# A change to a kernel

A Trainium2 kernel in raw Bass for eight cores. Each change is traced through the code before it is run; then its result is given, and at the end why.

## The inputs

From the reference program:

~~~python
kernel_name = 'mk_adj_resnorm_d1_adj_r2_98479e'
_drawn_inputs = setup_inputs
def setup_inputs(seed: int=0):
    np.random.seed(seed)
    _w = jnp.asarray
    def _rec_inputs():
        import jax
        import jax.numpy as jnp
        _gk = jax.random.key(seed)
        x = 7.22e-05 + 1 * jax.random.normal(jax.random.fold_in(_gk, 1), (128, 64, 256), jnp.float32)
        _a = jax.random.bernoulli(jax.random.fold_in(_gk, 2), 0.125, (64, 64))
        adj = _a.astype(jnp.int32)
        return (x, adj)
    x, adj = _rec_inputs()
    def _L0_gnn_setup():
        import jax, jax.numpy as jnp
        import numpy as np
        LEAKY_ALPHA = 0.01
        NEG_INF = -1000000000.0
        LN_EPS = 1e-05
        def _gat_heads(x, adj, W, a):
            O = W.shape[-1]
            Wh = jnp.einsum('bnf,hfo->bhno', x, W)
            f1 = jnp.einsum('bhno,ho->bhn', Wh, a[:, :O])
            f2 = jnp.einsum('bhno,ho->bhn', Wh, a[:, O:])
            e = f1[:, :, :, None] + f2[:, :, None, :]
            e = jnp.where(e > 0, e, LEAKY_ALPHA * e)
            e = jnp.where(adj[None, None] > 0, e, NEG_INF)
            attn = jax.nn.softmax(e, axis=-1)
            return jnp.einsum('bhnm,bhmo->bhno', attn, Wh)
        key = jax.random.key(seed)
        ks = jax.random.split(key, 10)
        B, N, F_in, F_hid, H, F_out, D_ff = (8, 1024, 256, 256, 4, 256, 256)
        s = 0.05
        return {'enc_inputs': jax.random.normal(ks[0], (B, N, F_in), jnp.float32), 'adj': jax.random.randint(ks[1], (N, N), 0, 2, jnp.int32), 'W_heads': jax.random.normal(ks[2], (H, F_in, F_hid), jnp.float32) * s, 'a_heads': jax.random.normal(ks[3], (H, 2 * F_hid), jnp.float32) * s, 'W_out': jax.random.normal(ks[4], (H * F_hid, F_out), jnp.float32) * s, 'a_out': jax.random.normal(ks[5], (2 * F_out,), jnp.float32) * s, 'w1': jax.random.normal(ks[6], (F_out, D_ff), jnp.float32) * s, 'b1': jnp.zeros((D_ff,), jnp.float32), 'w2': jax.random.normal(ks[7], (D_ff, F_out), jnp.float32) * s, 'b2': jnp.zeros((F_out,), jnp.float32), 'ln_gamma': jnp.ones((F_out,), jnp.float32), 'ln_beta': jnp.zeros((F_out,), jnp.float32)}
    _L0_gnn_all = _L0_gnn_setup()
    _L0_gnn_in = {k: v for k, v in _L0_gnn_all.items() if k in ('W_heads', 'a_heads', 'W_out', 'a_out', 'w1', 'b1', 'w2', 'b2', 'ln_gamma', 'ln_beta')}
    del _L0_gnn_all
    return {'x': x, 'adj': adj, 'L0_gnn_W_heads': _L0_gnn_in['W_heads'], 'L0_gnn_a_heads': _L0_gnn_in['a_heads'], 'L0_gnn_W_out': _L0_gnn_in['W_out'], 'L0_gnn_a_out': _L0_gnn_in['a_out'], 'L0_gnn_w1': _L0_gnn_in['w1'], 'L0_gnn_b1': _L0_gnn_in['b1'], 'L0_gnn_w2': _L0_gnn_in['w2'], 'L0_gnn_b2': _L0_gnn_in['b2'], 'L0_gnn_ln_gamma': _L0_gnn_in['ln_gamma'], 'L0_gnn_ln_beta': _L0_gnn_in['ln_beta']}
def setup_inputs(seed=0):
    import zlib
    import numpy as np
    out = dict(_drawn_inputs(seed))
    spreads = {'L0_gnn_b1': (0.0, 0.1),
     'L0_gnn_b2': (0.0, 0.1),
     'L0_gnn_ln_gamma': (1.0, 0.2),
     'L0_gnn_ln_beta': (0.0, 0.1)}
    factors = {}
    for name, (base, spread) in spreads.items():
        noise = np.random.default_rng([zlib.crc32(name.encode()), seed]).standard_normal(out[name].shape)
        drawn = base * np.exp(spread * noise) if base else spread * noise
        out[name] = jnp.asarray(drawn.astype(out[name].dtype))
    for name, factor in factors.items():
        out[name] = (out[name] * factor).astype(out[name].dtype)
    return out
~~~

## The kernel

This version passes the check below. Parts that the changes do not touch are left out, as marked.

~~~python
from contextlib import ExitStack
import concourse.bass as bass
from concourse import mybir
F32 = mybir.dt.float32
F32R = mybir.dt.float32r
BF16 = mybir.dt.bfloat16
ALU = mybir.AluOpType
ACT = mybir.ActivationFunctionType
X = mybir.AxisListType.X
CORES = 8
P = 128
T = 2
# ... lines 13 to 15 left out
S_STEPS, N_STEPS = 3, 2
UNITS = ((0, 1), (1, 1), (2, 2), (4, 2), (6, 2))
UNIT_BANKS = (6, 4, 5, 6, 6)
POOL_SPREADS, POOL_SHIFTS = (3, 4), (3,)
# ... lines 20 to 27 stand in the diff
    OT = O // P
    KT = HD * OT
    TILES = B * N // P
    ROWS = T * P
    J = T * HD
    WC = O + 2
    assert 2 * N == P and FT == OT == 2 and HD == 4 and TILES == CHUNKS * T and G == T * P // N
    with ExitStack() as ctx:
        def sb(name, shape, dt=F32):
            return ctx.enter_context(nc.sbuf_tensor(name, [P] + shape, dt))[:]
        def sem(name):
# ... lines 39 to 50 stand in the diff
        Wo_hi, Wo_lo = sb("Wo_hi", [KT, WC], F32R), sb("Wo_lo", [KT, WC], F32R)
        w12_sb = sb("w12_sb", [2, OT, O])
        w1_sb, w2_sb = w12_sb[:, 0], w12_sb[:, 1]
        score_w = sb("score_w", [FT, HD * 2])
        place_x = sb("place_x", [B, F])
        x_sb = place_x
        o_full = place_x.rearrange("p b f -> p (b f)")[:, 0:TILES * O].rearrange("p (t o) -> p t o", o=O)
        o_b2 = place_x.rearrange("p b f -> p (b f)")[:, TILES * O:].rearrange("p (t o) -> p t o", o=O)
        place_xT = sb("place_xT", [CHUNKS, FT, ROWS])
# ... lines 60 to 68 stand in the diff
        Wo_raw, wh_all = place_Wo[:, 0:KT * O].rearrange("p (k o) -> p k o", o=O), place_Wo.rearrange("p (t w) -> p t w", w=WC)
        xr = sb("xr", [TILES, O])
        x_hi, x_lo = sb("x_hi", [2, G, F], F32R), sb("x_lo", [2, G, F], F32R)
        f12 = sb("f12", [TILES, HD, 2])
# ... lines 73 to 80 left out
        att2, att2T = sb("att2", [TILES, P]), sb("att2T", [TILES, P])
        spare = sb("spare", [1])
        st1, mv1, ve1, rs1 = sb("st1", [TILES, 6]), sb("mv1", [TILES, 2]), sb("ve1", [TILES]), sb("rs1", [TILES])
        st2, mv2, ve2, rs2 = sb("st2", [TILES, 6]), sb("mv2", [TILES, 2]), sb("ve2", [TILES]), sb("rs2", [TILES])
        half = sb("half", [TILES])
# ... lines 86 to 98 stand in the diff
        f_done, f_out, s_done, sm1, exp1 = (sem(n) for n in ("f_done", "f_out", "s_done", "sm1", "exp1"))
        diag_ready, shifted = ([sem(n + "_v"), sem(n + "_p")] for n in ("diag_ready", "shifted"))
        scaled = sem("scaled")
        pt_done, pt_hi, pt_lo = sem("pt_done"), sem("pt_hi"), sem("pt_lo")
        y_done, y_hi_s, y_lo_s = sem("y_done"), sem("y_hi_s"), sem("y_lo_s")
        h_done, h_exp, h_min, h_elu, h_hi_s, h_lo_s = (sem(n) for n in ("h_done", "h_exp", "h_min", "h_elu", "h_hi_s", "h_lo_s"))
        w_done, w_out = [sem(f"w_done{t}") for t in range(T)], [sem(f"w_out{t}") for t in range(T)]
        diag2_ready, s2_done, exp2, z2_ready, pt2_done, pt2_out = (sem(n) for n in ("diag2_ready", "s2_done", "exp2", "z2_ready", "pt2_done", "pt2_out"))
        sm2, ln1, ln2 = ([sem(f"{n}_{j}") for j in range(len(RUNS))] for n in ("sm2", "ln1", "ln2"))
        o_done, o_exp, o_min, o_elu, ob_done, ot_done, ot_out = (sem(n) for n in ("o_done", "o_exp", "o_min", "o_elu", "ob_done", "ot_done", "ot_out"))
        h1_done, h1_relu, ff_done, xb_done, y_ready, stored = (sem(n) for n in ("h1_done", "h1_relu", "ff_done", "xb_done", "y_ready", "stored"))
        inv1_done, inv2_done, nm1 = (sem(n) for n in ("inv1_done", "inv2_done", "nm1"))
# ... lines 111 to 141 left out
        def y_psum(t):
            return ps[:, 2 * t:2 * t + 2].rearrange("p f (h n) -> p (f h) n", n=P)
        block = ctx.enter_context(nc.Block())
        @block.sync
# ... lines 146 to 174 stand in the diff
                sp.wait_ge(y_ready, j + 1)
                sp.dma_start(out[:, run_tiles(j)], xr[:, run_tiles(j)]).then_inc(stored, 16)
            sp.wait_ge(stored, 16 * len(RUNS))
        @block.gpsimd
        def _(pool):
# ... lines 180 to 184 left out
            def w_low(h):
                pool.wait_ge(wsplit_hi, h + 1)
                g_.tensor_sub(W_lo[:, h], W_raw[:, h], W_hi[:, h].bitcast(F32)).then_inc(wsplit_lo, 1)
            def wo_low(i):
                pool.wait_ge(wosplit_hi, i + 1)
                k = slice(i * OT, (i + 1) * OT)
                g_.tensor_sub(Wo_lo[:, k, 0:O], Wo_raw[:, k], Wo_hi[:, k, 0:O].bitcast(F32)).then_inc(wosplit_lo, 1)
# ... lines 192 to 195 left out
            def x_low(c):
                pool.wait_ge(xsplit_hi, split_count(c))
                if c >= 2:
                    pool.wait_ge(y_done, FT * T * (c - 1))
                g_.tensor_sub(x_lo[:, c % 2], x_sb[:, c * G:(c + 1) * G], x_hi[:, c % 2].bitcast(F32)).then_inc(xsplit_lo, 1)
            def spread_late_f2(u):
                pool.wait_ge(f_out, min(UNITS[u][0] // T + 1, len(TERM_COPIES)))
                pool.wait_ge(s_done, u - 1)
                g_.tensor_mul(*spread_operands(u)).then_inc(diag_ready[1], 1)
# ... lines 205 to 208 left out
            def h_low(c, h):
                pool.wait_ge(h_hi_s, HD * c + h + 1)
                if c:
                    for t in range(T):
                        pool.wait_ge(w_done[t], c)
                g_.tensor_sub(h_lo[:, h], h_full[:, h], h_hi[:, h].bitcast(F32)).then_inc(h_lo_s, 1)
            def add_b2(j):
# ... lines 216 to 219 left out
                pool.wait_ge(xsplit_lo, split_count(CHUNKS // 2 + (r.stop - 1) * O // (G * F)))
                g_.tensor_add(o_b2[:, r], o_full[:, r], b2_sb.unsqueeze(1).broadcast_to([P, RUNS[j][1], O])).then_inc(ob_done, 1)
            def add_beta():
                pool.wait_ge(s_xr, 16)
                g_.tensor_add(xr, xr, beta_sb.unsqueeze(1).broadcast_to([P, TILES, O])).then_inc(xb_done, 1)
            def inverse_1(j):
                pool.wait_ge(ln1[j], 4)
                r = run_tiles(j)
                g_.tensor_tensor(rs1[:, r], ve1[:, r], half[:, r], ALU.pow).then_inc(inv1_done, 1)
            def inverse_2(j):
                pool.wait_ge(ln2[j], 3)
                r = run_tiles(j)
                g_.tensor_tensor(rs2[:, r], ve2[:, r], half[:, r], ALU.pow).then_inc(inv2_done, 1)
            w_low(0)
            w_low(1)
# ... lines 235 to 269 stand in the diff
            add_b2(2)
# ... lines 271 to 278 stand in the diff
            inverse_2(3)
            inverse_2(4)
        @block.scalar
        def _(act):
# ... lines 283 to 285 left out
            def w_high(h):
                act.wait_ge(s_w[h], 16)
                copy(W_hi[:, h], W_raw[:, h]).then_inc(wsplit_hi, 1)
            def wo_high(i):
                if i == 0:
                    act.wait_ge(s_wo, 16)
# ... lines 292 to 298 stand in the diff
                b = slice(2 * t, 2 * t + 2)
                copy(x_hi[:, 0, b], x_sb[:, b]).then_inc(xsplit_hi, 1)
            def x_high(c):
                act.wait_ge(s_x[c], 16)
                if c >= 2:
                    act.wait_ge(y_done, FT * T * (c - 1))
                copy(x_hi[:, c % 2], x_sb[:, c * G:(c + 1) * G]).then_inc(xsplit_hi, 1)
            def exp_1(u):
                act.wait_ge(*count_of(u, POOL_SHIFTS, shifted))
                e = heads_of(e1_all, u)
                s_.activation(e, e, ACT.Exp).then_inc(exp1, 1)
            def pt_high(u):
# ... lines 311 to 324 left out
            def h_exps(c, h):
                act.wait_ge(h_done, HD * c + h + 1)
                if c:
                    act.wait_ge(h_lo_s, HD * (c - 1) + h + 1)
                s_.activation(h_full[:, h], ps[:, h], ACT.Exp).then_inc(h_exp, 1)
            def h_ramp(c, h):
                act.wait_ge(h_exp, HD * c + h + 1)
                s_.activation(h_full[:, h], h_full[:, h], ACT.Relu, bias=ones[:, 0:1], scale=-1.0).then_inc(h_min, 1)
            def h_high(c, h):
                act.wait_ge(h_elu, HD * c + h + 1)
                if c:
                    for t in range(T):
                        act.wait_ge(w_done[t], c)
                copy(h_hi[:, h], h_full[:, h]).then_inc(h_hi_s, 1)
            def w_copy(c, t):
                act.wait_ge(w_done[t], c + 1)
                if c == 0:
                    act.wait_ge(wosplit_lo, HD)
                copy(wh_all[:, c * T + t], ps[:, 4 + t, 0:WC]).then_inc(w_out[t], 1)
            def exp_2(j):
# ... lines 345 to 351 left out
            def pt2_copy(j):
                act.wait_ge(pt2_done, j + 1)
                copy(att2T[:, run_tiles(j)].rearrange("p t n -> p (t n)"), ps[:, RUN_BANKS[j], 0:RUNS[j][1] * P]).then_inc(pt2_out, 1)
            def o_exps(j):
# ... lines 356 to 361 left out
            def ot_copy(j):
                act.wait_ge(ot_done, j + 1)
                copy(oT[:, run_tiles(j)].rearrange("p t i n -> p (t i n)"), ps[:, RUN_BANKS[j], 0:RUNS[j][1] * O]).then_inc(ot_out, 1)
            def relu(j):
                act.wait_ge(h1_done, j + 1)
                n = RUNS[j][1] * P
                for ft in range(FT):
# ... lines 369 to 488 stand in the diff
        @block.vector
        def _(dve):
            v_ = nc.vector
            def setup():
                v_.memset(block_ones, 0.0).then_inc(s_const_v, 1)
# ... lines 494 to 496 left out
                v_.memset(block_ones[0:N, 0:N], 1.0)
                v_.memset(block_ones[N:P, N:P], 1.0).then_inc(s_const_v, 1)
                dve.wait_ge(s_const, 2)
                v_.tensor_copy(ident_b, ident)
# ... lines 501 to 507 stand in the diff
            def score_weights_v(h):
                dve.wait_ge(s_w[h], 16)
                dve.wait_ge(arow_done, h + 1)
                if h:
                    dve.wait_ge(scorew_out, h)
                for ft in range(FT):
                    for w in range(2):
                        last = v_.tensor_tensor_reduce(out=diag[:, ft, w * O:(w + 1) * O], in0=W_raw[:, h, ft], in1=ps[:, h, w * O:(w + 1) * O],
# ... lines 516 to 525 stand in the diff
                              Wo_hi[:, :, O:WC].bitcast(F32)).then_inc(wocols_lo, 1)
            def f_copy(part):
                c, k = TERM_COPIES[part]
                dve.wait_ge(f_done, c + k)
                v_.tensor_copy(f12[:, c * T:(c + k) * T].rearrange("p t h w -> p (t h w)"),
                               ps[:, TERM_BANKS[c], TERM_COLS[c]:TERM_COLS[c] + k * T * HD * 2]).then_inc(f_out, 1)
            def spread_f2(u):
                dve.wait_ge(f_out, min(UNITS[u][0] // T + 1, len(TERM_COPIES)))
                if u >= 2:
                    dve.wait_ge(s_done, u - 1)
                v_.tensor_mul(*spread_operands(u)).then_inc(diag_ready[0], 1)
            def scores_1(u):
                k, e = UNITS[u][1] * HD, heads_of(e1_all, u)
                psum = ps[:, UNIT_BANKS[u], 0:k * N].rearrange("p (j m) -> p j m", m=N)
                dve.wait_ge(s_done, u + 1)
                v_.tensor_add(e, psum, f_of(u, 0).unsqueeze(2).broadcast_to([P, k, N])).then_inc(sm1, 1)
            def shift_1(u):
# ... lines 543 to 550 left out
            def softmax_1(u):
# ... lines 552 to 558 left out
            def pt_low(u):
                for odd in range(2):
                    dve.wait_ge(pt_hi, 2 * u + odd + 1)
                    v_.tensor_sub(att_part(u, 1, odd), att_psum(u, odd), att_part(u, 0, odd).bitcast(F32)).then_inc(pt_lo, 1)
# ... lines 563 to 569 left out
            def h_finish(c, h):
                dve.wait_ge(h_min, HD * c + h + 1)
                v_.scalar_tensor_tensor(h_full[:, h], h_full[:, h], -1.0, ps[:, h], ALU.mult, ALU.max).then_inc(h_elu, 1)
# ... lines 573 to 594 left out
            def o_finish(j):
# ... lines 596 to 599 left out
                for i, t in enumerate(range(r.start, r.stop)):
                    last = v_.scalar_tensor_tensor(o_full[:, t], ps[:, RUN_BANKS[j], i * O:(i + 1) * O], rz2[:, t:t + 1], o_full[:, t],
# ... lines 602 to 630 left out
            def gamma_1(j):
                r = run_tiles(j)
                dve.wait_ge(ln1[j], 4)
                for t in range(r.start, r.stop):
                    last = v_.scalar_tensor_tensor(z_all[:, t], ffn_sum(j)(t), mv1[:, t, 0:1], gamma_sb, ALU.subtract, ALU.mult)
                last.then_inc(ln1[j], 1)
            def residual_1(j):
# ... lines 638 to 641 left out
                for t in range(r.start, r.stop):
                    last = v_.scalar_tensor_tensor(xr[:, t], z_all[:, t], rs1[:, t:t + 1], xr[:, t], ALU.mult, ALU.add)
                last.then_inc(ln1[j], 1)
            def stats_2(j):
                dve.wait_ge(ln1[j], 6)
                statistics(j, ln2[j], 0, lambda t: xr[:, t], st2, mv2, ve2)
            def norm_2(j):
                r = run_tiles(j)
                dve.wait_ge(inv2_done, j + 1)
                for t in range(r.start, r.stop):
                    last = v_.tensor_scalar(xr[:, t], xr[:, t], mv2[:, t, 0:1], rs2[:, t:t + 1], ALU.subtract, ALU.mult)
                last.then_inc(y_ready, 1)
            setup()
# ... lines 655 to 753 stand in the diff
            gamma_1(4)
# ... lines 755 to 760 stand in the diff
        def _(pe):
            mm = nc.tensor.matmul
            def three(place, pairs, first=True, last=True):
                n = len(pairs)
                for i, ((a_hi, a_lo), (b_hi, b_lo)) in enumerate(pairs):
                    mm(place, a_hi, b_hi, start=first and i == 0, stop=False)
                    mm(place, a_hi, b_lo, start=False, stop=False)
                    ins = mm(place, a_lo, b_hi, start=False, stop=last and i == n - 1)
                return ins
# ... lines 770 to 791 stand in the diff
                    for ft in range(FT):
# ... lines 793 to 806 stand in the diff
                    pe.wait_ge(s_const_v, 3)
                    pe.wait_ge(s_mask, 1)
                if unit_before(u) is not None:
                    pe.wait_ge(pt_lo, 2 * (unit_before(u) + 1))
# ... lines 811 to 813 left out
                mm(place, block_ones, diag[:, u % 2, 0:place.shape[1]], start=False, stop=True).then_inc(s_done, 1)
            def att_transpose(u):
                pe.wait_ge(scaled, u + 1)
                att = heads_of(e1_all, u).rearrange("p (k h) m -> p k (h m)", h=2)
                for k in range(att.shape[1]):
                    ins = nc.tensor.transpose(ps[:, UNIT_BANKS[u], k * P:(k + 1) * P], att[:, k], ident)
                ins.then_inc(pt_done, 1)
            def attend(c, t, ft):
# ... lines 822 to 825 left out
                for b in range(2):
                    n = slice(b * N, (b + 1) * N)
                    place = ps[:, 2 * t + ft].rearrange("p (h n) -> p h n", n=P)[:, :, n]
                    for i, xs in enumerate((x_hi, x_lo)):
                        ins = mm(place, xs[:, c % 2, 2 * t + b, ft * P:(ft + 1) * P], att1T[:, (c * T + t) % (2 * T), :, n], start=i == 0, stop=i == 1)
                ins.then_inc(y_done, 1)
            def head(c, h):
# ... lines 833 to 836 left out
                for ot in range(OT):
                    o = slice(ot * P, (ot + 1) * P)
                    ins = three(ps[:, h, ot * ROWS:(ot + 1) * ROWS],
# ... lines 840 to 869 left out
            def att2_transpose(j):
                r = run_tiles(j)
                pe.wait_ge(exp2, j + 1)
                for i, t in enumerate(range(r.start, r.stop)):
                    ins = nc.tensor.transpose(ps[:, RUN_BANKS[j], i * P:(i + 1) * P], att2[:, t], ident)
                ins.then_inc(pt2_done, 1)
            def attend_2(j):
                r = run_tiles(j)
                pe.wait_ge(pt2_out, j + 1)
                for i, t in enumerate(range(r.start, r.stop)):
                    ins = mm(ps[:, RUN_BANKS[j], i * O:(i + 1) * O], att2T[:, t], wh_all[:, t, 0:O], start=True, stop=True)
                ins.then_inc(o_done, 1)
            def out_transpose(j):
                r = run_tiles(j)
                pe.wait_ge(o_elu, j + 1)
                for i, t in enumerate(range(r.start, r.stop)):
                    for ot in range(OT):
                        k = i * O + ot * P
                        ins = nc.tensor.transpose(ps[:, RUN_BANKS[j], k:k + P], o_full[:, t, ot * P:(ot + 1) * P], ident)
                ins.then_inc(ot_done, 1)
            def ffn_in(j):
# ... lines 891 to 894 left out
                for ft in range(FT):
                    for ot in range(OT):
                        ins = mm(ps[:, RUN_BANKS[j], ft * n:(ft + 1) * n], w1_sb[:, ot, ft * P:(ft + 1) * P], oT[:, r, ot],
                                 start=ot == 0, stop=ot == OT - 1)
                ins.then_inc(h1_done, 1)
            def ffn_add(j):
                pe.wait_ge(ob_done, j + 1)
                pe.wait_ge(h1_relu, j + 1)
                mm(ps[:, RUN_BANKS[j], 0:O], ident, o_b2[:, RUNS[j][0]], start=True, stop=False)
            def ffn_out(j):
                r = run_tiles(j)
                pe.wait_ge(h1_relu, j + 1)
                for i, t in enumerate(range(r.start, r.stop)):
                    for ft in range(FT):
                        ins = mm(ps[:, RUN_BANKS[j], i * O:(i + 1) * O], h1[:, t, ft], w2_sb[:, ft], start=ft == 0 and not SUM_ON_PE[j],
                                 stop=ft == FT - 1)
                ins.then_inc(ff_done, 1)
            def keep_warm(n):
# ... lines 913 to 1029 stand in the diff
def kernel(**inputs):
    import numpy as _np
    import concourse.bacc as _bacc
    from concourse import mybir as _mybir
    from concourse.bass_utils import run_bass_kernel_spmd as _run
    def laid(a):
        return _np.ascontiguousarray(a)
    g = {k.replace("L0_gnn_", ""): _np.asarray(a) for k, a in inputs.items()}
    x, W, W_out = g["x"], g["W_heads"], g["W_out"]
    B, N, F = x.shape
    share = B // CORES
    tiles = share * N // P
# ... lines 1042 to 1059 stand in the diff
    for c in range(CORES):
        own = x[c * share:(c + 1) * share]
        rows = own.reshape(tiles, P, F)
        per_core.append(dict(
            in_x_nodes=laid(_np.concatenate([own.reshape(tiles // T, -1, N, F).transpose(0, 2, 1, 3)] * 2, axis=1)),
            in_x_cols=laid(rows.reshape(tiles // T, T * P, FT, P).transpose(0, 3, 2, 1)),
# ... lines 1066 to 1072 stand in the diff
        args.append(nc.dram_tensor("in_" + name, a.shape, _mybir.dt.from_np(a.dtype), kind="ExternalInput").ap())
    args.append(nc.dram_tensor("out_0", (P, tiles, F), _mybir.dt.float32, kind="ExternalOutput").ap())
    build(nc, *args)
    results = _run(nc, per_core, core_ids=list(range(CORES))).results
    return _np.concatenate([results[c]["out_0"].transpose(1, 0, 2).reshape(share, N, F) for c in range(CORES)], axis=0)
~~~

## The check

Each version is built for the chip and then run in the instruction-level simulator with its race detector on. The run must end, and the outputs must be finite and agree with the reference within bounds. A version can fail by a data race, a semaphore race, a deadlock, NaN or inf, wrong values, a read of memory that it has not written, or a refusal by the build. The simulator fills memory that was never written with NaN and refuses most reads of bytes that still belong to an earlier tile.

## Change 1, to the kernel above

~~~diff
--- before.py
+++ after.py
@@ -20,8 +20,7 @@
 RUNS = ((0, 2), (2, 2), (4, 2), (6, 1), (7, 1))
 RUN_BANKS = (7, 7, 6, 0, 7)
 SUM_ON_PE = (False, False, False, True, True)
-VH = 2
-def build(nc, x_nodes, x_cols, x_rows, adj2, W, W_t, W_out, W_out_t, w12, small, a_row, rows3, out):
+def build(nc, x_nodes, x_cols, x_rows, table, W, W_out, W_out_t, w12, a_row, rows3, out):
     CHUNKS, N2, G, F = x_nodes.shape
     HD, _, FT, O = W.shape
     N, B = N2 // 2, CHUNKS * G
@@ -39,12 +38,12 @@
             return ctx.enter_context(nc.semaphore(name))
         ident, ident_b, ident64 = sb("ident", [P]), sb("ident_b", [P], BF16), sb("ident64", [N])
         block_ones, ones = sb("block_ones", [P]), sb("ones", [1])
-        adj_sb, mask64, mask_b = sb("adj_sb", [N], mybir.dt.int32), sb("mask64", [N]), sb("mask_b", [J, N], BF16)
-        small_sb = sb("small_sb", [HD * OT * 2 + OT * 2 + FT])
-        a_sb = small_sb[:, 0:HD * OT * 2].rearrange("p (h i w) -> p h i w", h=HD, i=OT)
-        ao_sb = small_sb[:, HD * OT * 2:HD * OT * 2 + OT * 2].rearrange("p (i w) -> p i w", i=OT)
-        b1_sb = small_sb[:, HD * OT * 2 + OT * 2:]
-        a_row_sb = sb("a_row_sb", [VH, 2, O])[0:1]
+        mask64, mask_b = sb("mask64", [N]), sb("mask_b", [J, N], BF16)
+        table_sb = sb("table_sb", [N + OT * 2 + FT], mybir.dt.int32)
+        adj_sb, small_sb = table_sb[:, 0:N], table_sb[:, N:].bitcast(F32)
+        ao_sb = small_sb[:, 0:OT * 2].rearrange("p (i w) -> p i w", i=OT)
+        b1_sb = small_sb[:, OT * 2:]
+        a_row_sb = sb("a_row_sb", [HD, 2, O])[0:1]
         rows3_sb = sb("rows3_sb", [3, O])
         b2_sb, gamma_sb, beta_sb = rows3_sb[:, 0], rows3_sb[:, 1], rows3_sb[:, 2]
         W_hi, W_lo = sb("W_hi", [HD, FT, O], F32R), sb("W_lo", [HD, FT, O], F32R)
@@ -60,9 +59,7 @@
         xT, oT = place_xT, place_xT.rearrange("p c f r -> p (c f r)").rearrange("p (t i n) -> p t i n", i=OT, n=P)
         place_W = sb("place_W", [HD, FT, O])
         W_raw, h1 = place_W, place_W.rearrange("p h f o -> p (h f o)").rearrange("p (t i n) -> p t i n", i=FT, n=P)
-        place_Wt = sb("place_Wt", [TILES * HD * N])
-        Wt_sb = place_Wt[:, 0:(HD - VH) * OT * F].rearrange("p (h i f) -> p h i f", i=OT, f=F)
-        e1_all = place_Wt.rearrange("p (j m) -> p j m", m=N)
+        e1_all = sb("e1_all", [TILES * HD, N])
         place_Wot = sb("place_Wot", [OT, KT * P])
         Wot_sb, z_all = place_Wot, place_Wot.rearrange("p i k -> p (i k)").rearrange("p (t o) -> p t o", o=O)
         place_Wo = sb("place_Wo", [KT * WC])
@@ -86,13 +83,12 @@
         ps = ctx.enter_context(nc.psum_tensor("ps", [P, 8, 512], F32))[:]
         BOOT, WO_COLS = 7, 64
         TERM_BANKS, TERM_COLS, TERM_COPIES = (7, 5, 7, 7), (0, 0, 128, 144), ((0, 1), (1, 1), (2, 2))
-        s_small, s_arow, s_adj, s_rows3, s_wot, s_wo, s_w12, s_xr = (sem("load_" + n) for n in ("small", "a_row", "adj", "rows3", "wot", "wo", "w12", "xr"))
-        s_wt = [sem(f"load_wt{i}") for i in range(HD - VH)]
+        s_table, s_arow, s_rows3, s_wot, s_wo, s_w12, s_xr = (sem("load_" + n) for n in ("table", "a_row", "rows3", "wot", "wo", "w12", "xr"))
         s_w = [sem(f"load_w{i}") for i in range(HD)]
         s_xt = [sem(f"load_xt{c}") for c in range(CHUNKS)]
         s_x = [sem(f"load_x{c}") for c in range(CHUNKS)]
         s_const, s_const_v, s_mask = sem("const"), sem("const_v"), sem("mask")
-        arow_done, scorew_done, scorew_out = sem("arow_done"), sem("scorew_done"), sem("scorew_out")
+        arow_done, scorew_out = sem("arow_done"), sem("scorew_out")
         wocols_done, wocols_hi, wocols_lo = sem("wocols_done"), sem("wocols_hi"), sem("wocols_lo")
         wsplit_hi, wsplit_lo, wosplit_hi, wosplit_lo = sem("wsplit_hi"), sem("wsplit_lo"), sem("wosplit_hi"), sem("wosplit_lo")
         xsplit_hi, xsplit_lo = sem("xsplit_hi"), sem("xsplit_lo")
@@ -146,29 +142,25 @@
         def _(sp):
             def load_w(h):
                 sp.dma_start(W_raw[:, h], W[h]).then_inc(s_w[h], 16)
-            def load_wt(h):
-                sp.dma_start(Wt_sb[:, h], W_t[h]).then_inc(s_wt[h], 16)
             def load_xt(c):
                 sp.dma_start(xT[:, c], x_cols[c]).then_inc(s_xt[c], 16)
             def load_x(c):
                 sp.dma_start(x_sb[:, c * G:(c + 1) * G], x_nodes[c]).then_inc(s_x[c], 16)
             load_w(0)
-            load_wt(0)
             load_w(1)
-            load_wt(1)
             load_xt(0)
+            load_x(0)
             load_xt(1)
+            load_w(2)
+            load_w(3)
             sp.dma_start(Wot_sb, W_out_t).then_inc(s_wot, 16)
-            load_x(0)
+            sp.dma_start(Wo_raw, W_out).then_inc(s_wo, 16)
+            load_x(1)
+            load_xt(2)
             load_xt(3)
-            load_w(2)
-            load_xt(2)
-            load_x(1)
-            load_w(3)
-            sp.dma_start(Wo_raw, W_out).then_inc(s_wo, 16)
             load_x(2)
+            sp.dma_start(w12_sb, w12).then_inc(s_w12, 16)
             sp.dma_start(rows3_sb, rows3).then_inc(s_rows3, 16)
-            sp.dma_start(w12_sb, w12).then_inc(s_w12, 16)
             load_x(3)
             sp.dma_start(xr, x_rows).then_inc(s_xr, 16)
             for j in range(len(RUNS)):
@@ -235,35 +227,35 @@
             x_low_first(0)
             x_low_first(1)
             w_low(2)
+            w_low(3)
+            x_low(1)
             spread_late_f2(3)
-            x_low(1)
-            w_low(3)
+            spread_late_f2(4)
+            wo_low(0)
+            wo_low(1)
+            wo_low(2)
+            wo_low(3)
             h_low(0, 0)
-            wo_low(0)
+            h_low(0, 1)
             less_max(3)
-            wo_low(1)
-            h_low(0, 1)
-            wo_low(2)
             h_low(0, 2)
-            wo_low(3)
             h_low(0, 3)
-            spread_late_f2(4)
+            add_beta()
             x_low(2)
+            x_low(3)
             h_low(1, 0)
             h_low(1, 1)
             h_low(1, 2)
             h_low(1, 3)
-            x_low(3)
-            add_beta()
             add_b2(0)
             h_low(2, 0)
             h_low(2, 1)
             h_low(2, 2)
+            h_low(2, 3)
             inverse_1(0)
-            h_low(2, 3)
+            inverse_2(0)
             add_b2(1)
             h_low(3, 0)
-            inverse_2(0)
             h_low(3, 1)
             h_low(3, 2)
             h_low(3, 3)
@@ -271,8 +263,8 @@
             inverse_1(1)
             inverse_2(1)
             add_b2(3)
+            inverse_1(2)
             add_b2(4)
-            inverse_1(2)
             inverse_2(2)
             inverse_1(3)
             inverse_1(4)
@@ -292,7 +284,7 @@
                 k = slice(i * OT, (i + 1) * OT)
                 copy(Wo_hi[:, k, 0:O], Wo_raw[:, k]).then_inc(wosplit_hi, 1)
             def wo_columns_high():
-                act.wait_ge(wocols_done, 1)
+                act.wait_ge(wocols_done, KT)
                 copy(Wo_hi[:, :, O:WC], ps[:, BOOT, WO_COLS:WO_COLS + KT * 2].rearrange("p (k w) -> p k w", w=2)).then_inc(wocols_hi, 1)
             def x_high_first(t):
                 act.wait_ge(s_x[0], 16)
@@ -369,120 +361,119 @@
                     last = s_.activation(h1[:, run_tiles(j), ft], ps[:, RUN_BANKS[j], ft * n:(ft + 1) * n], ACT.Relu, bias=b1_sb[:, ft:ft + 1])
                 last.then_inc(h1_relu, 1)
             act.dma_start(a_row_sb, a_row).then_inc(s_arow, 16)
-            act.dma_start(adj_sb, adj2).then_inc(s_adj, 16)
-            act.dma_start(small_sb, small).then_inc(s_small, 16)
+            act.dma_start(table_sb, table).then_inc(s_table, 16)
             w_high(0)
             w_high(1)
+            x_high_first(0)
+            x_high_first(1)
             exp_1(0)
             exp_1(1)
-            x_high_first(0)
-            x_high_first(1)
-            wo_columns_high()
+            w_high(2)
             pt_high(0)
+            w_high(3)
             pt_high(1)
-            w_high(2)
             first_y_high(0, 0)
             first_y_high(0, 1)
             first_y_high(1, 0)
             first_y_high(1, 1)
+            wo_columns_high()
+            exp_1(2)
+            wo_high(0)
+            wo_high(1)
             x_high(1)
+            wo_high(2)
+            wo_high(3)
             h_exps(0, 0)
             h_ramp(0, 0)
-            exp_1(2)
-            w_high(3)
             h_exps(0, 1)
+            h_ramp(0, 1)
             h_high(0, 0)
-            h_ramp(0, 1)
+            pt_high(2)
+            h_high(0, 1)
             h_exps(0, 2)
-            wo_high(0)
-            wo_high(1)
+            h_exps(0, 3)
             h_ramp(0, 2)
-            h_high(0, 1)
-            pt_high(2)
-            h_exps(0, 3)
             h_ramp(0, 3)
+            h_high(0, 2)
             exp_1(3)
-            wo_high(2)
-            wo_high(3)
-            h_high(0, 2)
+            h_high(0, 3)
             y_high(1, 0)
             y_high(1, 1)
-            h_high(0, 3)
+            x_high(2)
+            x_high(3)
+            w_copy(0, 0)
+            w_copy(0, 1)
             pt_high(3)
-            x_high(2)
             h_exps(1, 0)
             h_ramp(1, 0)
             h_exps(1, 1)
-            w_copy(0, 1)
             h_ramp(1, 1)
-            w_copy(0, 0)
+            exp_2(0)
             h_high(1, 0)
+            h_exps(1, 2)
             h_high(1, 1)
-            x_high(3)
-            h_exps(1, 2)
             h_ramp(1, 2)
-            exp_2(0)
+            pt2_copy(0)
             h_exps(1, 3)
             h_ramp(1, 3)
+            h_high(1, 2)
             exp_1(4)
-            h_high(1, 2)
-            pt2_copy(0)
             h_high(1, 3)
             y_high(2, 0)
             y_high(2, 1)
             o_exps(0)
+            w_copy(1, 1)
+            pt_high(4)
+            w_copy(1, 0)
             h_exps(2, 0)
-            w_copy(1, 0)
+            h_ramp(2, 0)
             ot_copy(0)
-            pt_high(4)
-            h_ramp(2, 0)
             h_exps(2, 1)
-            w_copy(1, 1)
             h_ramp(2, 1)
+            h_exps(2, 2)
+            h_ramp(2, 2)
+            relu(0)
             h_high(2, 0)
-            h_exps(2, 2)
-            relu(0)
-            h_high(2, 1)
-            h_ramp(2, 2)
             h_exps(2, 3)
             h_ramp(2, 3)
+            h_high(2, 1)
             h_high(2, 2)
             h_high(2, 3)
             y_high(3, 0)
             y_high(3, 1)
             exp_2(1)
+            w_copy(2, 1)
             pt2_copy(1)
             w_copy(2, 0)
-            w_copy(2, 1)
+            o_exps(1)
             h_exps(3, 0)
             h_ramp(3, 0)
-            o_exps(1)
+            h_exps(3, 1)
+            ot_copy(1)
+            h_high(3, 0)
             exp_2(2)
-            h_exps(3, 1)
+            h_exps(3, 2)
             h_ramp(3, 1)
-            h_high(3, 0)
-            h_exps(3, 2)
-            ot_copy(1)
+            pt2_copy(2)
             h_ramp(3, 2)
             h_high(3, 1)
-            pt2_copy(2)
             h_exps(3, 3)
             h_high(3, 2)
+            h_ramp(3, 3)
             relu(1)
-            h_ramp(3, 3)
             o_exps(2)
             h_high(3, 3)
             w_copy(3, 0)
+            ot_copy(2)
             w_copy(3, 1)
-            ot_copy(2)
             exp_2(3)
-            exp_2(4)
             pt2_copy(3)
-            pt2_copy(4)
             relu(2)
             o_exps(3)
+            exp_2(4)
+            pt2_copy(4)
+            ot_copy(3)
             o_exps(4)
-            ot_copy(3)
             relu(3)
             ot_copy(4)
             relu(4)
@@ -501,7 +492,7 @@
                 v_.tensor_add(ident64, ident[:, 0:N], ident[:, N:P]).then_inc(s_const_v, 1)
                 v_.memset(att2, 0.0)
             def mask():
-                dve.wait_ge(s_adj, 16)
+                dve.wait_ge(s_table, 16)
                 v_.tensor_scalar(mask64, adj_sb, 0.0, BIG, ALU.is_gt, ALU.mult).then_inc(s_const_v, 1)
                 dve.wait_ge(s_const_v, 4)
                 v_.tensor_scalar(mask_b, mask64.unsqueeze(1).broadcast_to([P, J, N]), -BIG, None, ALU.add).then_inc(s_mask, 1)
@@ -516,10 +507,6 @@
                                                        scale=1.0, scalar=0.0, op0=ALU.mult, op1=ALU.add,
                                                        accum_out=score_w[:, ft, h * 2 + w:h * 2 + w + 1])
                 last.then_inc(scorew_out, 1)
-            def score_w_copy():
-                dve.wait_ge(scorew_done, 1)
-                n = (HD - VH) * 2
-                v_.tensor_copy(score_w[:, :, VH * 2:], ps[:, BOOT, 0:FT * n].rearrange("p (f k) -> p f k", k=n)).then_inc(scorew_out, 1)
             def wo_columns_low():
                 dve.wait_ge(wocols_hi, 1)
                 v_.tensor_sub(Wo_lo[:, :, O:WC], ps[:, BOOT, WO_COLS:WO_COLS + KT * 2].rearrange("p (k w) -> p k w", w=2),
@@ -655,99 +642,99 @@
             mask()
             score_weights_v(0)
             score_weights_v(1)
-            score_w_copy()
+            score_weights_v(2)
+            score_weights_v(3)
             f_copy(0)
             spread_f2(0)
-            f_copy(1)
             spread_f2(1)
-            spread_f2(2)
             scores_1(0)
             shift_1(0)
             scores_1(1)
             shift_1(1)
             softmax_1(0)
             softmax_1(1)
-            wo_columns_low()
             pt_low(0)
+            f_copy(1)
             pt_low(1)
-            scores_1(2)
+            spread_f2(2)
             first_y_low(0, 0)
             first_y_low(0, 1)
             first_y_low(1, 0)
             first_y_low(1, 1)
+            scores_1(2)
+            shift_1(2)
+            wo_columns_low()
+            softmax_1(2)
             f_copy(2)
-            shift_1(2)
+            scores_1(3)
             h_finish(0, 0)
-            scores_1(3)
-            softmax_1(2)
+            shift_1(3)
             h_finish(0, 1)
-            shift_1(3)
+            pt_low(2)
             h_finish(0, 2)
-            pt_low(2)
             h_finish(0, 3)
             softmax_1(3)
             y_low(1, 0)
             y_low(1, 1)
+            spread_g2(0)
             pt_low(3)
+            scores_2(0)
             h_finish(1, 0)
-            spread_g2(0)
             h_finish(1, 1)
-            scores_2(0)
+            sums_2(0)
             scores_1(4)
+            h_finish(1, 2)
             shift_1(4)
-            h_finish(1, 2)
             h_finish(1, 3)
             softmax_1(4)
             y_low(2, 0)
-            sums_2(0)
             y_low(2, 1)
             o_finish(0)
+            pt_low(4)
+            spread_g2(1)
             h_finish(2, 0)
-            spread_g2(1)
-            pt_low(4)
             h_finish(2, 1)
             h_finish(2, 2)
+            h_finish(2, 3)
             add_out(0)
-            h_finish(2, 3)
             stats_1(0)
+            scores_2(1)
             gamma_1(0)
-            scores_2(1)
             y_low(3, 0)
+            residual_1(0)
             y_low(3, 1)
             sums_2(1)
-            residual_1(0)
             spread_g2(2)
+            stats_2(0)
+            o_finish(1)
+            norm_2(0)
+            h_finish(3, 0)
             scores_2(2)
-            o_finish(1)
-            h_finish(3, 0)
             sums_2(2)
             h_finish(3, 1)
-            stats_2(0)
             h_finish(3, 2)
             h_finish(3, 3)
             o_finish(2)
             add_out(1)
             stats_1(1)
+            spread_g2(3)
             gamma_1(1)
-            norm_2(0)
-            spread_g2(3)
             residual_1(1)
+            scores_2(3)
             spread_g2(4)
-            scores_2(3)
-            scores_2(4)
             stats_2(1)
             sums_2(3)
-            sums_2(4)
+            scores_2(4)
             norm_2(1)
             o_finish(3)
-            o_finish(4)
+            sums_2(4)
             add_out(2)
             stats_1(2)
+            o_finish(4)
             gamma_1(2)
             residual_1(2)
             stats_2(2)
             stats_1(3)
-            norm_2(2)
             gamma_1(3)
             stats_1(4)
             residual_1(3)
@@ -755,6 +742,7 @@
             stats_2(3)
             residual_1(4)
             stats_2(4)
+            norm_2(2)
             norm_2(3)
             norm_2(4)
         @block.tensor
@@ -770,22 +758,11 @@
             def a_spread():
                 pe.wait_ge(s_const_v, 2)
                 pe.wait_ge(s_arow, 16)
-                for h in range(VH):
+                for h in range(HD):
                     mm(ps[:, h], block_ones[0:1, 0:1].broadcast_to([1, P]), a_row_sb[:, h].rearrange("p w o -> p (w o)"), start=True, stop=True).then_inc(arow_done, 1)
-            def score_weights():
-                pe.wait_ge(s_small, 16)
-                for h in range(HD - VH):
-                    pe.wait_ge(s_wt[h], 16)
-                    for ft in range(FT):
-                        k = (ft * (HD - VH) + h) * 2
-                        for ot in range(OT):
-                            ins = mm(ps[:, BOOT, k:k + 2], Wt_sb[:, h, ot, ft * P:(ft + 1) * P], a_sb[:, VH + h, ot], start=ot == 0, stop=ot == OT - 1)
-                ins.then_inc(scorew_done, 1)
             def score_terms(c):
                 if c == 0:
-                    pe.wait_ge(scorew_out, VH + 1)
-                if c == 2:
-                    pe.wait_ge(wocols_lo, 1)
+                    pe.wait_ge(scorew_out, HD)
                 pe.wait_ge(s_xt[c], 16)
                 for t in range(T):
                     k = TERM_COLS[c] + t * HD * 2
@@ -793,14 +770,13 @@
                         ins = mm(ps[:, TERM_BANKS[c], k:k + HD * 2], xT[:, c, ft, t * P:(t + 1) * P], score_w[:, ft],
                                  start=ft == 0, stop=ft == FT - 1)
                 ins.then_inc(f_done, 1)
-            def wo_columns():
-                pe.wait_ge(s_wot, 16)
-                pe.wait_ge(s_small, 16)
-                pe.wait_ge(f_out, 1)
-                for k in range(KT):
-                    for ot in range(OT):
-                        ins = mm(ps[:, BOOT, WO_COLS + 2 * k:WO_COLS + 2 * k + 2], Wot_sb[:, ot, k * P:(k + 1) * P], ao_sb[:, ot],
-                                 start=ot == 0, stop=ot == OT - 1)
+            def wo_column(k):
+                if k == 0:
+                    pe.wait_ge(s_wot, 16)
+                    pe.wait_ge(s_table, 16)
+                for ot in range(OT):
+                    ins = mm(ps[:, BOOT, WO_COLS + 2 * k:WO_COLS + 2 * k + 2], Wot_sb[:, ot, k * P:(k + 1) * P], ao_sb[:, ot],
+                             start=ot == 0, stop=ot == OT - 1)
                 ins.then_inc(wocols_done, 1)
             def score_spread(u):
                 if u == 0:
@@ -913,117 +889,123 @@
                 for i in range(n):
                     mm(ps[:, 3, 0:P], block_ones, block_ones, start=True, stop=True)
             a_spread()
-            score_weights()
             score_terms(0)
-            score_terms(1)
             score_spread(0)
             score_spread(1)
-            score_spread(2)
-            wo_columns()
+            score_terms(1)
             att_transpose(0)
             att_transpose(1)
             attend(0, 0, 0)
             attend(0, 0, 1)
             attend(0, 1, 0)
             attend(0, 1, 1)
+            score_spread(2)
+            wo_column(0)
+            wo_column(1)
+            wo_column(2)
+            wo_column(3)
+            wo_column(4)
+            wo_column(5)
+            wo_column(6)
+            wo_column(7)
+            head(0, 0)
+            head(0, 1)
             score_terms(2)
             score_terms(3)
-            head(0, 0)
-            head(0, 1)
-            score_spread(3)
             head(0, 2)
             head(0, 3)
+            score_spread(3)
             att_transpose(2)
             project(0, 0, 0)
+            project(0, 1, 0)
+            project(0, 0, 1)
+            project(0, 1, 1)
             attend(1, 0, 0)
-            project(0, 1, 0)
             attend(1, 0, 1)
             attend(1, 1, 0)
             attend(1, 1, 1)
-            project(0, 1, 1)
-            project(0, 0, 1)
+            project(0, 1, 2)
+            project(0, 0, 2)
+            project(0, 1, 3)
+            project(0, 0, 3)
             att_transpose(3)
-            project(0, 0, 2)
-            project(0, 1, 2)
             head(1, 0)
             head(1, 1)
-            project(0, 1, 3)
-            project(0, 0, 3)
-            head(1, 2)
             score_spread_2(0)
             score_spread(4)
+            head(1, 2)
+            att2_transpose(0)
+            attend(2, 0, 0)
+            attend(2, 0, 1)
             head(1, 3)
-            attend(2, 0, 0)
+            attend_2(0)
             project(1, 1, 0)
-            attend(2, 0, 1)
             project(1, 0, 0)
-            att2_transpose(0)
-            project(1, 1, 1)
             project(1, 0, 1)
-            attend_2(0)
             attend(2, 1, 0)
             attend(2, 1, 1)
-            project(1, 0, 2)
+            project(1, 1, 1)
             project(1, 1, 2)
             project(1, 1, 3)
+            att_transpose(4)
+            project(1, 0, 2)
             project(1, 0, 3)
-            att_transpose(4)
             head(2, 0)
             out_transpose(0)
             head(2, 1)
             head(2, 2)
             ffn_in(0)
+            attend(3, 0, 0)
             head(2, 3)
             ffn_out(0)
-            attend(3, 0, 0)
             project(2, 0, 0)
-            project(2, 0, 1)
+            project(2, 1, 0)
             score_spread_2(1)
             attend(3, 0, 1)
             attend(3, 1, 0)
             attend(3, 1, 1)
-            project(2, 1, 0)
+            project(2, 0, 1)
             project(2, 1, 1)
             project(2, 1, 2)
+            project(2, 1, 3)
+            att2_transpose(1)
             project(2, 0, 2)
-            att2_transpose(1)
             project(2, 0, 3)
-            project(2, 1, 3)
+            attend_2(1)
             head(3, 0)
-            attend_2(1)
+            head(3, 1)
             score_spread_2(2)
-            head(3, 1)
+            out_transpose(1)
             head(3, 2)
-            out_transpose(1)
+            head(3, 3)
             att2_transpose(2)
-            head(3, 3)
+            project(3, 0, 0)
+            project(3, 1, 0)
             ffn_in(1)
             attend_2(2)
-            project(3, 1, 0)
-            project(3, 0, 0)
+            project(3, 0, 1)
             ffn_out(1)
-            project(3, 0, 1)
             project(3, 0, 2)
             project(3, 0, 3)
+            out_transpose(2)
             project(3, 1, 1)
             project(3, 1, 2)
+            score_spread_2(3)
             project(3, 1, 3)
-            out_transpose(2)
-            score_spread_2(3)
-            keep_warm(1)
-            score_spread_2(4)
             ffn_in(2)
             att2_transpose(3)
-            att2_transpose(4)
+            score_spread_2(4)
             attend_2(3)
-            attend_2(4)
             ffn_out(2)
             out_transpose(3)
+            att2_transpose(4)
+            keep_warm(1)
+            attend_2(4)
+            ffn_in(3)
+            keep_warm(2)
             out_transpose(4)
-            keep_warm(2)
-            ffn_in(3)
+            ffn_add(3)
             ffn_in(4)
-            ffn_add(3)
             ffn_out(3)
             ffn_add(4)
             ffn_out(4)
@@ -1042,18 +1024,14 @@
     HD, _, O = W.shape
     FT, OT = F // P, O // P
     D = g["w1"].shape[1]
-    small = _np.concatenate([g["a_heads"].reshape(HD, 2, OT, P).transpose(3, 0, 2, 1).reshape(P, -1),
-                             g["a_out"].reshape(2, OT, P).transpose(2, 1, 0).reshape(P, -1),
-                             g["b1"].reshape(-1, P).T], axis=1)
+    small = laid(_np.concatenate([g["a_out"].reshape(2, OT, P).transpose(2, 1, 0).reshape(P, -1), g["b1"].reshape(-1, P).T], axis=1))
     shared = {
-        "in_adj": laid(_np.concatenate([g["adj"]] * 2, axis=0)),
+        "in_table": laid(_np.concatenate([_np.concatenate([g["adj"]] * 2, axis=0).astype(_np.int32), small.view(_np.int32)], axis=1)),
         "in_W": laid(W.reshape(HD, FT, P, O).transpose(0, 2, 1, 3)),
-        "in_W_t": laid(W[2:].reshape(HD - 2, F, OT, P).transpose(0, 3, 2, 1)),
-        "in_a_row": laid(g["a_heads"][:2].reshape(1, 2, 2, O)),
+        "in_a_row": laid(g["a_heads"].reshape(1, HD, 2, O)),
         "in_W_out": laid(W_out.reshape(-1, P, O).transpose(1, 0, 2)),
         "in_W_out_t": laid(W_out.T.reshape(OT, P, -1).transpose(1, 0, 2)),
         "in_w12": laid(_np.stack([g["w1"].reshape(OT, P, D), g["w2"].reshape(-1, P, O)]).transpose(2, 0, 1, 3)),
-        "in_small": laid(small),
         "in_rows3": laid(_np.broadcast_to(_np.stack([g["b2"], g["ln_gamma"], g["ln_beta"]])[None], (P, 3, O))),
     }
     per_core = []
@@ -1066,7 +1044,7 @@
             in_x_rows=laid(rows.transpose(1, 0, 2)),
             **shared))
     nc = _bacc.Bacc("TRN2", target_bir_lowering=False, num_devices=CORES)
-    order = ["x_nodes", "x_cols", "x_rows", "adj", "W", "W_t", "W_out", "W_out_t", "w12", "small", "a_row", "rows3"]
+    order = ["x_nodes", "x_cols", "x_rows", "table", "W", "W_out", "W_out_t", "w12", "a_row", "rows3"]
     args = []
     for name in order:
         a = per_core[0]["in_" + name]
~~~

### Trace

**Step 1. Hunks in order.**
- Signature: `adj2`, `small` and `W_t` go, `table` comes in, and `VH` goes.
- Allocations: `table_sb` holds the adjacency, `ao_sb` and `b1_sb`. `a_row_sb` grows to four heads. `e1_all` stands alone.
- Semaphores: `s_table` replaces `s_small` and `s_adj`. `s_wt` and `scorew_done` go.
- SP: loads are reordered and the two `load_wt` go.
- Pool: `w_low`, `x_low`, `wo_low`, `add_beta`, `inverse_*` and `spread_late_f2(4)` move.
- ACT: `wo_columns_high` waits for `KT` and moves; most of the list is reordered.
- DVE: `score_w_copy` goes, `score_weights_v(2)` and `(3)` come in, and the list is reordered.
- PE: `a_spread` covers four heads. `score_weights` goes. `score_terms` loses its `wocols_lo` wait. `wo_columns` becomes `wo_column(k)` without its `f_out` wait. The list is reordered.
- Host: the arrays are repacked to match.

**Step 2. Table and views.** The host row is 64 adjacency words, then 4 `a_out` words, then 2 `b1` words: 70. `table_sb` is `N + OT * 2 + FT` = 64+4+2 = 70. `small.view(int32)` is undone by `.bitcast(F32)`, so the bits survive. `mask` waits `s_table` 16, and `wo_column(0)` waits it before `ao_sb`. The `b1_sb` read in `relu` comes after PE work that itself follows `wo_column(0)`. Every new name has a writer before its reader.

**Step 3. Space.** `e1_all` is 8*4*64 words, the size of the old `place_Wt`. `a_row_sb` grows from 4096 to 8192 bytes. The rest changes by 280-256-88 = -64 bytes. Net growth is about 4 KiB per partition. The total cannot be formed, because allocations are left out.

**Step 4. Score weights.** `a_spread` runs h=0..3 into banks 0..3, 2*256 = 512 fp32 each, one full bank. `score_weights_v(h)` waits `s_w[h]`, `arow_done` h+1 and `scorew_out` h, so the `diag` scratch is serialised. It increments `scorew_out` to 1, 2, 3, 4. `score_terms(0)` waits `HD` = 4, so all eight columns of `score_w` are ready. `diag` is next written by `spread_f2(0)`, after `f_copy(0)`, which needs `f_done` 1 and hence `scorew_out` 4. The removed copy leaves no unwritten column. `attend(0, ...)` overwrites banks 0..3 only after softmax work that follows this chain.

**Step 5. The `f_out` wait removed from wo_column.** Could `wo_column(0)` write bank 7 while `f_copy(0)` reads columns 0..15 there? PE runs `score_spread(0)` earlier. The DVE product feeding it, `spread_f2(0)`, waits `f_out` 1. The visible `score_spread` body omits its `diag_ready` wait, but the transposes that follow wait `scaled`, whose values come from `scores_1(0)`, placed after `f_copy(0)` on DVE. That read is over.

**Step 6. Bank 5.** `score_terms(1)` writes bank 5, and `f_copy(1)` reads it after `f_done` 2. `spread_f2(2)` waits `f_out` 2 and makes the operand for unit 2, which also uses bank 5. Order holds if the unseen `diag_ready` wait is as its name says.

**Step 7. wo_column counting.** Each call increments `wocols_done`; calls 0..7 give 8, and `KT` = HD*OT = 8. ACT therefore reads columns 64..79 after all eight groups close. Each `start` clears the bank's bits, but earlier groups in it are complete, so no sum is lost.

**Step 8. The `wocols_lo` wait removed from score_terms(2).** Readers of bank 7 columns 64..79 are:
- ACT `copy(Wo_hi[:, :, O:WC], ps[:, BOOT, WO_COLS:...])`, after `first_y_high(1, 1)`.
- DVE `v_.tensor_sub(Wo_lo[:, :, O:WC], ps[:, BOOT, ...])`, after `first_y_low(1, 1)`, `scores_1(2)` and `shift_1(2)`.

PE after `wo_column(7)` runs `head(0, 0)`, `head(0, 1)`, `score_terms(2)`. The last writes `ps[:, TERM_BANKS[2], 128...]`, and `TERM_BANKS[2]` is 7. Columns 128..143 miss 64..79, but the bank and all four quadrants are the same. The Trainium skill's PSUM page states that a TensorE write against a ScalarE or VectorE read in one bank and quadrant is a collision even at disjoint columns.

**Step 9. Does anything else order it?** `score_terms(2)` now waits only `s_xt[2]`; the SP list has no wait before that load. `head(0, h)` needs the split W and the split Y of chunk 0. Their producers are `w_high` and `w_low` for h = 0 and 1, `first_y_high` and `first_y_low`, all issued before the two readers on their engines. Four lines of `head` are left out, but its operands need nothing from `wo_columns_high` or `wo_columns_low`. The increment of `wocols_lo` had its visible wait only in the removed line. A later wait in `project` (also partly unseen) comes after `score_terms(2)` on PE. Nothing printed orders the DVE read before the write.

**Step 10. Is the overlap real in time?** DVE must finish `scores_1(2)` and `shift_1(2)` before its read, while PE runs two heads of matmuls after `y_lo` arrives. The two streams are independent there, so either may come first.

**Step 11. Deadlock, first part.** Pool `spread_late_f2(3)` needs `f_out` 3, from `score_terms(3)` after `head(0, 1)`. That needs `w_low(1)`, earlier on Pool. DVE `f_copy(2)` follows `softmax_1(2)`, fed by ACT `exp_1(2)` after `wo_columns_high`, fed by PE before the heads. `spread_late_f2(4)` needs `s_done` 3, given by `score_spread(2)`. DVE `scores_1(3)` needs `score_spread(3)`, fed by the Pool product of `spread_late_f2(3)`. No cycle.

**Step 12. Deadlock, last part.** Pool `inverse_2(0)` needs `stats_2(0)`, which needs `inverse_1(0)` ahead of it. At the tail PE `out_transpose(3)` needs `o_finish(3)`, before which DVE needs `score_spread_2(4)`, already issued. `norm_2(2)` still precedes `norm_2(3)`, so `y_ready` 3 still means run 2. `ffn_add(3)` needs `relu(3)`, which ACT issues before `ot_copy(4)`. No cycle shows.

**Step 13. Weighing.** Values, counts, names and progress hold on the printed lines. The one open place is bank 7: `score_terms(2)` against the reads in `wo_columns_high` and `wo_columns_low`, whose only ordering wait was removed. The forecast is a race reported as a PSUM bank conflict, with the reservation that four lines of `head` are unseen.

Verdict before the run: it fails with a data race (chance of passing: 24 in 100).

### Result

The version failed with a data race.

~~~text
PsumBankConflict: PSUM bank conflict (core 0): PE WRITE(ps) and the earlier DVE READ(ps) both use PSUM bank 7, partitions 0-31, and nothing orders them: the earlier instruction is DVE instruction #74 and engine PE is only synchronized with DVE instructions through #69.
Prior Instruction I-632 : DVE TensorTensor wait:S[wocols_hi]>=1 out=[dt.float32r@Wo_lo_set+256:[[2064, 128], [258, 8], [1, 2]]] in=[dt.float32@ps_set+3648:[[4096, 128], [1, 16]], dt.float32@Wo_hi_set+256:[[2064, 128], [258, 8], [1, 2]]] op=AluOpType.subtract  update:S[wocols_lo]++1
Current Instruction I-1057 :  PE Matmult wait:S[load_xt2]>=16 out=[dt.float32@ps_set+3712:[[4096, 128], [1, 8]]] in=[dt.float32@score_w_set:[[16, 128], [1, 8]], dt.float32@place_xT_set+1024:[[2048, 128], [1, 128]]] start_tensor_calc=True stop_tensor_calc=False tile_size=(128, 128) tile_position=(0, 0) 
~~~

## Trying a fix

Steps 8 and 9 found this fault: I-632 is the wo_columns_low read at wocols_hi>=1, I-1057 the first score_terms(2) matmul at load_xt2>=16, both in bank 7. The removed wocols_lo wait must return; it also follows the ACT read through wocols_hi.

~~~diff
--- before.py
+++ after.py
@@ -764,4 +764,6 @@
                 if c == 0:
                     pe.wait_ge(scorew_out, HD)
+                if c == 2:
+                    pe.wait_ge(wocols_lo, 1)
                 pe.wait_ge(s_xt[c], 16)
                 for t in range(T):
~~~

The wait puts both bank 7 readers before score_terms(2), and score_terms(3) follows on PE. The DVE read needs score_spread(2) and the eight wo_column calls, all issued earlier on PE, and nothing before it needs score_terms(2), so no cycle appears. One increment meets the count of 1, and no space is added. The remaining risk is a second ordering fault hidden in reordered work whose waits are left out, such as project. Chance of passing: 89 in 100.

The patched version passed the check.

The pass confirms that restoring the `wocols_lo` wait is enough in the simulator, with every reordered list kept; the patched version was not run on a chip. The patch cures the fault. It takes back one removed wait and gives up the overlap of `score_terms(2)` with the readback of the `wo_column` results. The feared second fault, in `project` or elsewhere, did not show. The printed lines show no other place to mend.

## Why change 1 failed

The deciding rule is that of the Trainium skill's PSUM page: two engines may not access one bank and quadrant at the same time, disjoint columns included, so something has to order them. Before the change, `pe.wait_ge(wocols_lo, 1)` in `score_terms(2)` did so for both reads.

By that page a chip run could be harmed: if the accesses overlap, the collision error is raised and the read mostly returns wrong data. Not run on a chip.

The trace in hindsight. The forecast was right. Step 8 decided it, with step 9 showing that nothing printed restored the order. On the printed lines the ACT read in `wo_columns_high` is likewise unordered in the failing code, but the message does not name it.

The result settles the reservation about `head`: its left-out lines do not order PE behind the DVE read. Steps 5 and 6 leaned partly on left-out waits, and the passing run reports no conflict there. The deadlock checks of steps 11 and 12 hold: the patched version keeps the failing version's order lists, adds one wait on PE, and ran to its end in the simulator.

To carry over. When a change drops a wait before a matmul or reorders the engines' lists, list every ScalarE and VectorE read or write that may still be pending in the PSUM bank and quadrants it writes, disjoint columns included, and find what orders each one.
